# Conditioned adapter, causal tree-feature attention and top-one expert layer over four batches

A Trainium2 kernel in raw Bass, and a series of changes to it. Each change is traced through the code, then its result is given.

The kernel walks one static list, `ORDER`, on five engines: a prologue that prepares weights and the first batches, then 12 attention units per batch with other steps placed in the gaps between them. Steps that need a PSUM work bank are numbered by `WORK` and alternate between `work[0]` and `work[1]`; the tensor engine fills a bank and increments `filled`, and the scalar or vector engine evicts it and increments `emptied` of that bank. Attention units use `s_ps` for scores, a four-slot `prob` ring for exponentials and `c_ps` for context and denominators, ordered by `scored`, `exped`, `masked`, `summed`, `added`, `closed` and `ctx_ready`. For each batch, `zT` and `zs` then produce routing scores, `zo` and `zoT` spread the chosen expert's coefficients, and `out` adds the result to `x_nat` and stores it. Several buffers are reused under those same counts: `x_t` has three batch slots, and `ex_t`, `tiles` and `zo_t` lie inside `wdec`.

## The inputs

The reference program's inputs, by name, type and shape:

~~~text
x: float32 [4, 512, 256]
cond_512: float32 [4, 128]
L0_cond_down_project: float32 [256, 64]
L0_cond_down_gamma: float32 [128, 64]
L0_cond_down_beta: float32 [128, 64]
L0_cond_up_project: float32 [64, 256]
L0_cond_up_gamma: float32 [128, 256]
L0_cond_up_beta: float32 [128, 256]
L0_attn_Wp: float32 [256, 40]
L0_attn_bp: float32 [40]
L0_attn_Wv: float32 [256, 256]
L0_attn_Wo: float32 [256, 256]
L0_cond2_W_dec: float32 [128, 7710]
L0_cond2_b_dec: float32 [7710]
L0_cond2_V: float32 [30, 256]
L0_ffn_gate_w: float32 [8, 256]
L0_ffn_expert_w: float32 [8, 256, 256]
~~~

## The kernel

This version passes the check below.

~~~python
from contextlib import ExitStack
import concourse.bass as bass
from concourse import mybir
F32 = mybir.dt.float32
F16 = mybir.dt.float16
ALU = mybir.AluOpType
ACT = mybir.ActivationFunctionType
AX_X = mybir.AxisListType.X
P = 128
B, T, D = 4, 512, 256
TT = T // P
DC = D // P
HD = 64
H, DEPTH = 8, 5
DH = D // H
NF = 2 ** DEPTH
HG = 4
NG = H // HG
K = 30
KP = 32
E = 8
CW = 2 * P
U_COLS = D * K // 4
U_PIECE = U_COLS // 4
UNITS = [(g, *u) for chunk in (((0, 0, 256, True, False), (1, 128, 128, True, True)),
                               ((0, 256, 256, False, False), (1, 256, 256, False, False), (2, 256, 256, True, False),
                                (3, 384, 128, True, True))) for g in range(NG) for u in chunk]
BU = len(UNITS)
ALL = B * BU
BC = 2 * NG
RING = 4
LONG = 4
def unit(u):
    return u // BU, UNITS[u % BU]
def diagonals(u):
    return sum(unit(i)[1][4] for i in range(u + 1))
def chunks(u):
    return sum(unit(i)[1][5] for i in range(u + 1))
def place(u):
    first = u
    while first % BU and not unit(first - 1)[1][5]:
        first -= 1
    return chunks(u) - unit(u)[1][5], u - first
def long(m):
    return m % BC >= NG
def longs(m):
    return sum(long(i) for i in range(m + 1))
def adds(u):
    return sum(long(place(i)[0]) and place(i)[1] > 0 for i in range(min(u + 1, ALL)))
ALL_T, FIRST, SECOND = (0, 1, 2, 3), (0, 1), (2, 3)
PROLOGUE = [("cond",), ("gdn", (0,)), ("xT", 0, 0), ("xT", 0, 1), ("gup", 0), ("down", 0), ("up", 0, 0), ("up", 0, 1),
            ("VL", 0, 0), ("VL", 0, 1), ("VL", 0, 2), ("VL", 0, 3), ("gdn", (1, 2, 3)), ("gup", 1), ("feat", 0),
            ("xT", 1, 0), ("gup", 2), ("xT", 1, 1), ("gup", 3), ("phi", 0, 0), ("down", 1), ("phi", 0, 1), ("wT",),
            ("up", 1, 0), ("up", 1, 1), ("woT",), ("U", 0), ("Q",), ("U", 1), ("U", 2), ("VL", 1, 0), ("U", 3),
            ("VL", 1, 1), ("eT", 0), ("VL", 1, 2), ("eT", 1), ("VL", 1, 3), ("eT", 2), ("feat", 1), ("ubT",),
            ("eT", 3), ("start",)]
def between(b):
    n1, n2, prv = b + 1, b + 2, b - 1
    gaps = [[] for _ in range(BU)]
    if n1 < B:
        gaps[0] += [("phi", n1, 0)]
        gaps[1] += [("phi", n1, 1)]
    if b == 0:
        gaps[0] += [("G", 0)]
        gaps[1] += [("eT", 4)]
        gaps[3] += [("eT", 5)]
        gaps[5] += [("eT", 6)]
        gaps[6] += [("eT", 7), ("Uadd",)]
        gaps[7] += [("G", 1)]
        gaps[9] += [("WoU",)]
    if prv >= 0:
        gaps[1] += [("zT", prv, ALL_T)]
        gaps[2] += [("zs", prv, ALL_T), ("zo", prv, 0)]
        gaps[3] += [("zo", prv, 1)]
        gaps[5] += [("zoT", prv, 0)]
        gaps[6] += [("out", prv, 0), ("zoT", prv, 1)]
        gaps[7] += [("out", prv, 1)]
        gaps[9] += [("out", prv, 2)]
        gaps[11] += [("out", prv, 3)]
    if n2 < B:
        gaps[2] += [("xT", n2, 0), ("xT", n2, 1)]
        gaps[3] += [("down", n2)]
        gaps[4] += [("up", n2, 0), ("up", n2, 1)]
        gaps[8] += [("VL", n2, 0), ("VL", n2, 1)]
        gaps[10] += [("VL", n2, 2), ("VL", n2, 3)]
        gaps[11] += [("feat", n2)]
    if b == B - 1:
        gaps[7] += [("zT", b, FIRST)]
        gaps[8] += [("zs", b, FIRST), ("zo", b, 0)]
        gaps[10] += [("zoT", b, 0), ("out", b, 0)]
        gaps[11] += [("out", b, 1)]
    return gaps
ORDER = list(PROLOGUE)
_open = []
for _b in range(B):
    for _i, _gap in enumerate(between(_b)):
        _u = _b * BU + _i
        ORDER += [("unit", _u)] + _open
        _m = place(_u)[0]
        _open = [("den", _m)] if UNITS[_i][5] and long(_m) else []
        ORDER += _gap
ORDER += _open + [("zT", B - 1, SECOND), ("zs", B - 1, SECOND), ("zo", B - 1, 1), ("zoT", B - 1, 1),
                  ("out", B - 1, 2), ("out", B - 1, 3)]
NO_BANK = ("unit", "den", "start", "Uadd", "feat", "zo")
WORK = {s: n for n, s in enumerate(s for s in ORDER if s[0] not in NO_BANK)}
def build(nc, x, cond, down_project, down_gamma, down_beta, up_project, up_gamma, up_beta, Wp, bp, Wv, Wo,
          W_dec, b_dec, V, gate_w, expert_w, out):
    with ExitStack() as ctx:
        def sb(name, shape, dt=F32):
            return ctx.enter_context(nc.sbuf_tensor(name, shape, dt))
        def ps(name, shape, dt=F32):
            return ctx.enter_context(nc.psum_tensor(name, shape, dt))
        def sem(name):
            return ctx.enter_context(nc.semaphore(name))
        x_nat = sb("x_nat", [P, B, TT, D])
        cond_nat = sb("cond_nat", [B, P])
        gam_dn = sb("gam_dn", [P, 2 * HD])
        gam_up = sb("gam_up", [P, 2 * D])
        dproj = sb("dproj", [P, DC, HD])
        uproj = sb("uproj", [P, D])
        w_vl = sb("w_vl", [P, DC, D + H * DEPTH])
        bp_b = sb("bp_b", [P, H * DEPTH])
        wo = sb("wo", [P, DC, D])
        wdec = sb("wdec", [P, (D + 1) * K])
        bdec = sb("bdec", [P, DC, K])
        bdec_row = sb("bdec_row", [B, K])
        v4 = sb("v4", [P, D])
        gate = sb("gate", [E, D])
        ex_nat = sb("ex_nat", [P, E, DC, D])
        ident = sb("ident", [P, P])
        level = sb("level", [P, HG, NF])
        level_d = sb("level_d", [P, HG * NF])
        rootc = sb("rootc", [P, 1])
        ones = sb("ones", [P, DH])
        rank8 = sb("rank8", [P, TT, E])
        cond_b = sb("cond_b", [P, B, P])
        cond_c = sb("cond_c", [P, KP])
        w_tmp = sb("w_tmp", [P, B * DC * HD])
        u_tmp = sb("u_tmp", [P, D])
        w_dn = sb("w_dn", [P, B, DC, HD])
        w_up = sb("w_up", [P, B, D])
        u_row = sb("u_row", [P, U_COLS + K])
        u_raw = sb("u_raw", [P, DC, B, K])
        u_w = sb("u_w", [P, DC, B, KP])
        ub_row = sb("ub_row", [B, TT, KP])
        ub_col = sb("ub_col", [P, B])
        wt = sb("wt", [P, DC * P + DC * E])
        wo_t = sb("wo_t", [P, DC, D])
        wo_u = sb("wo_u", [P, DC, B * KP])
        q_bd = sb("q_bd", [P, TT, E])
        ex_t = wdec[:, 0:E * DC * D].rearrange("p (e c f) -> p e c f", e=E, c=DC)
        tiles = wdec[:, E * DC * D:E * DC * D + 2 * HG * CW].rearrange("p (i h q) -> p i h q", i=2, h=HG)
        gexp = sb("gexp", [P, 2, D])
        x_t = sb("x_t", [P, 3, DC, T])
        act_t = sb("act_t", [P, T // 2])
        h_t = sb("h_t", [P, DC, T])
        v_two = sb("v_two", [P, 2, TT, D])
        v_sb = [v_two[:, 0], v_two[:, 1], ex_nat[:, 0:2].rearrange("p e c d -> p (e c) d")]
        logit = sb("logit", [P, TT, H * DEPTH])
        sign = sb("sign", [P, TT * H, DEPTH])
        feat = sb("feat", [P, TT * H, NF])
        feat_h = sb("feat_h", [P, NG, 5 * T], F16)
        st = sb("st", [P, 2, NG, HG, 2 * T], F16)
        prob = sb("prob", [P, RING, HG, CW])
        rden = sb("rden", [P, CW])
        ctx_t = sb("ctx_t", [P, 2, NG, T])
        z_t = sb("z_t", [P, P])
        z_nat = sb("z_nat", [P, TT, KP])
        smax = sb("smax", [P, TT])
        kmax = sb("kmax", [P, TT])
        hit = sb("hit", [P, TT, E])
        key = sb("key", [P, TT, E])
        pick = sb("pick", [P, TT, E])
        zo = sb("zo", [P, TT, E, KP])
        zo_t = wdec[:, E * DC * D + 2 * HG * CW:E * DC * D + 2 * HG * CW + 2 * T].rearrange("p (c t) -> p c t", c=2)
        u_dram = nc.dram_tensor("u_scratch", (B, D * K), F32, kind="Internal").ap()
        s_ps = ps("s_ps", [P, 2, HG, CW])
        c_ps = [ps(f"c_ps{i}", [P, 2 * CW]) for i in range(2)]
        work = [ps(f"work{i}", [P, T]) for i in range(2)]
        ld_cond, ld_gdn, ld_gup, ld_dp, ld_up, ld_vl, ld_bp = [sem("ld_" + n) for n in
                                                             ("cond", "gdn", "gup", "dp", "up", "vl", "bp")]
        ld_wo, ld_wdec, ld_bdec, ld_v, ld_gate, ld_ex = [sem("ld_" + n) for n in
                                                         ("wo", "wdec", "bdec", "v", "gate", "ex")]
        ld_x = [sem(f"ld_x{b}") for b in range(B)]
        v_zero = sem("v_zero")
        ident_ready = sem("ident_ready")
        consts = sem("consts")
        rootc_ready = sem("rootc_ready")
        cond_ready = sem("cond_ready")
        wdn_ready = sem("wdn_ready")
        wup_ready = sem("wup_ready")
        filled = sem("filled")
        emptied = [sem(f"emptied{i}") for i in range(2)]
        logit_ready = sem("logit_ready")
        sign_ready = sem("sign_ready")
        feat_ready = sem("feat_ready")
        stacked = [sem(f"stacked{b}") for b in range(B)]
        high_ready = sem("high_ready")
        copies_ready = sem("copies_ready")
        halves_ready = sem("halves_ready")
        scored = sem("scored")
        exped = sem("exped")
        masked = sem("masked")
        summed = sem("summed")
        added = sem("added")
        closed = sem("closed")
        ctx_ready = sem("ctx_ready")
        u_rows = sem("u_rows")
        u_stored = sem("u_stored")
        u_moved = sem("u_moved")
        u_ready = sem("u_ready")
        zo_ready = sem("zo_ready")
        chain_v = sem("chain_v")
        chain_p = sem("chain_p")
        stored = sem("stored")
        def full(eng, step):
            eng.wait_ge(filled, WORK[step] + 1)
        def done(eng, step):
            eng.wait_ge(emptied[WORK[step] % 2], WORK[step] // 2 + 1)
        def bank(step):
            return work[WORK[step] % 2]
        def empty(step):
            return emptied[WORK[step] % 2]
        block = ctx.enter_context(nc.Block())
        @block.sync
        def _(sp):
            sp.dma_start(cond_nat[:], cond).then_inc(ld_cond, 16)
            sp.dma_start(gam_dn[:, 0:HD], down_gamma).then_inc(ld_gdn, 16)
            sp.dma_start(gam_dn[:, HD:2 * HD], down_beta).then_inc(ld_gdn, 16)
            sp.dma_start(x_nat[:, 0], x[0].rearrange("(t p) d -> p t d", p=P)).then_inc(ld_x[0], 16)
            sp.dma_start(w_vl[:, :, 0:D], Wv.rearrange("(c p) n -> p c n", p=P)).then_inc(ld_vl, 16)
            sp.dma_start(w_vl[:, :, D:], Wp.rearrange("(c p) n -> p c n", p=P)).then_inc(ld_vl, 16)
            sp.dma_start(x_nat[:, 1], x[1].rearrange("(t p) d -> p t d", p=P)).then_inc(ld_x[1], 16)
            sp.dma_start(wdec[:], W_dec).then_inc(ld_wdec, 16)
            sp.dma_start(ex_nat[:], expert_w.rearrange("e (c p) h -> p e c h", p=P)).then_inc(ld_ex, 16)
            for s in ORDER:
                if s[0] == "phi" and s[2] == NG - 1:
                    b = s[1]
                    sp.wait_ge(copies_ready, NG * (b + 1))
                    sp.wait_ge(halves_ready, NG * (b + 1))
                    if b >= 2:
                        sp.wait_ge(scored, BU * (b - 1))
                    for q, pair in enumerate((0, 1, 3, 2)):
                        for h in range(HG):
                            sp.dma_start(st[NF * q:NF * (q + 1), b % 2, :, h, :],
                                         feat_h[NF * h:NF * (h + 1), :, T * pair:T * (pair + 2)]
                                         ).then_inc(stacked[b], 16)
                    if b + 2 < B:
                        sp.dma_start(x_nat[:, b + 2], x[b + 2].rearrange("(t p) d -> p t d", p=P)
                                     ).then_inc(ld_x[b + 2], 16)
                elif s == ("U", 3):
                    done(sp, s)
                    for j in range(4):
                        sp.dma_start(u_dram[:, U_COLS * j:U_COLS * (j + 1)], u_row[KP * j:KP * j + B, 0:U_COLS]
                                     ).then_inc(u_stored, 16)
                    sp.wait_ge(u_stored, 16 * 4)
                    for c in range(DC):
                        sp.dma_start(u_raw[:, c], u_dram[:, P * K * c:P * K * (c + 1)].rearrange(
                            "b (p k) -> p b k", k=K)).then_inc(u_moved, 16)
                elif s[0] == "out":
                    _, b, t = s
                    done(sp, s)
                    sp.dma_start(out[b, P * t:P * (t + 1), :], x_nat[:, b, t, :]).then_inc(stored, 16)
            sp.wait_ge(stored, 16 * TT * B)
        @block.gpsimd
        def _(pool):
            nc.gpsimd.memset(ident[:], 0.0).then_inc(chain_p, 1)
            pool.wait_ge(chain_p, 1)
            nc.gpsimd.affine_select(out=ident[:], in_=ident[:], compare_op=ALU.not_equal, fill=1.0, base=0,
                                    pattern=[[-1, P]], channel_multiplier=1).then_inc(ident_ready, 1)
            nc.gpsimd.memset(v4[:], 0.0).then_inc(v_zero, 1)
            for m in range(DEPTH + 1):
                lo, hi = (0, 1) if m == 0 else (2 ** (m - 1), 2 ** m)
                c = (2.0 ** (1 - max(m, 1)) - 2.0 ** -DEPTH) / DEPTH
                nc.gpsimd.memset(level[:, :, lo:hi], c ** 0.5)
            for e in range(E):
                nc.gpsimd.memset(rank8[:, :, e:e + 1], float(E - e))
            nc.gpsimd.memset(feat[:, :, 0:1], 1.0)
            nc.gpsimd.memset(ones[:], 1.0)
            nc.gpsimd.memset(q_bd[:], 0.0)
            nc.gpsimd.memset(u_w[:], 0.0)
            nc.gpsimd.memset(ub_row[:], 0.0).then_inc(consts, 1)
            pool.wait_ge(v_zero, 1)
            pool.dma_start(bp_b[:], bp.rearrange("(a n) -> a n", a=1).broadcast_to([P, H * DEPTH])
                           ).then_inc(ld_bp, 16)
            pool.dma_start(wo[:], Wo.rearrange("(c p) n -> p c n", p=P)).then_inc(ld_wo, 16)
            for j in range(4):
                pool.dma_start(v4[KP * j:KP * j + K, :], V).then_inc(ld_v, 16)
            pool.dma_start(gate[:], gate_w).then_inc(ld_gate, 16)
            pool.dma_start(bdec[:], b_dec[0:D * K].rearrange("(c p k) -> p c k", p=P, k=K)).then_inc(ld_bdec, 16)
            pool.dma_start(bdec_row[:], b_dec[D * K:].rearrange("(a k) -> a k", a=1).broadcast_to([B, K])
                           ).then_inc(ld_bdec, 16)
            for s in ORDER:
                if s == ("start",) or s[0] == "unit":
                    for u in (0, 1) if s == ("start",) else (s[1] + 2,):
                        if u < ALL and unit(u)[1][4]:
                            pool.wait_ge(exped, u + 1)
                            tri = prob[:, u % RING, :, 0:P]
                            nc.gpsimd.affine_select(out=tri, in_=tri, compare_op=ALU.is_ge, fill=0.0, base=0,
                                                    pattern=[[0, HG], [1, P]], channel_multiplier=-1
                                                    ).then_inc(masked, 1)
                elif s[0] == "zo":
                    _, b, hf = s
                    done(pool, ("zs", b, ALL_T if b < B - 1 else SECOND if hf else FIRST))
                    for t in (2 * hf, 2 * hf + 1):
                        ins = nc.gpsimd.tensor_tensor(zo[:, t], z_nat[:, t:t + 1, :].broadcast_to([P, E, KP]),
                                                      pick[:, t, :].unsqueeze(2).broadcast_to([P, E, KP]), ALU.mult)
                    ins.then_inc(zo_ready, 1)
        @block.scalar
        def _(act):
            act.dma_start(gam_up[:, 0:D], up_gamma).then_inc(ld_gup, 16)
            act.dma_start(gam_up[:, D:2 * D], up_beta).then_inc(ld_gup, 16)
            act.dma_start(dproj[:], down_project.rearrange("(c p) n -> p c n", p=P)).then_inc(ld_dp, 16)
            act.dma_start(uproj[0:HD, :], up_project).then_inc(ld_up, 16)
            act.dma_start(uproj[HD:2 * HD, :], up_project).then_inc(ld_up, 16)
            for s in ORDER:
                if s == ("start",) or s[0] == "unit":
                    for u in (0, 1) if s == ("start",) else (s[1] + 2,):
                        if u < ALL:
                            n = unit(u)[1][3]
                            act.wait_ge(scored, u + 1)
                            if u >= RING:
                                act.wait_ge(summed, u - RING + 1)
                                if adds(u - RING + 1):
                                    act.wait_ge(added, adds(u - RING + (place(u - RING)[1] == 0)))
                            nc.scalar.activation(prob[:, u % RING, :, 0:n], s_ps[:, u % 2, :, 0:n],
                                                 ACT.Exp).then_inc(exped, 1)
                elif s[0] == "xT":
                    full(act, s)
                    nc.scalar.copy(x_t[:, s[1] % 3, s[2], :], bank(s)[:]).then_inc(empty(s), 1)
                elif s[0] == "VL":
                    _, b, t = s
                    full(act, s)
                    act.wait_ge(logit_ready, TT * b + t + 1)
                    nc.scalar.copy(v_sb[b % 3][:, t, :], bank(s)[:, 0:D]).then_inc(empty(s), 1)
                    if t == TT - 1:
                        if b >= 1:
                            act.wait_ge(feat_ready, b)
                        nc.scalar.activation(sign[:], logit[:].rearrange("p t (h l) -> p (t h) l", l=DEPTH),
                                             ACT.Tanh, scale=0.5).then_inc(sign_ready, 1)
                elif s[0] == "phi":
                    _, b, g = s
                    slots = feat_h[:, g, :].rearrange("p (n t) -> p n t", t=T)
                    if b == 0 and g == 0:
                        act.wait_ge(rootc_ready, 1)
                    full(act, s)
                    if b >= 1:
                        act.wait_ge(stacked[b - 1], 16 * 4 * HG)
                    nc.scalar.activation(slots[:, 0, :], bank(s)[:], ACT.Copy, scale=rootc[:]).then_inc(high_ready, 1)
                    act.wait_ge(high_ready, NG * b + g + 1)
                    nc.scalar.copy(slots[:, 1, :], slots[:, 0, :])
                    nc.scalar.copy(slots[:, 4, :], slots[:, 0, :]).then_inc(copies_ready, 1)
                elif s[0] == "wT":
                    full(act, s)
                    nc.scalar.copy(wt[:], bank(s)[:, 0:DC * (P + E)]).then_inc(empty(s), 1)
                elif s[0] == "woT":
                    full(act, s)
                    nc.scalar.copy(wo_t[:].rearrange("p c n -> p (c n)"), bank(s)[:]).then_inc(empty(s), 1)
                elif s[0] == "eT":
                    full(act, s)
                    nc.scalar.copy(ex_t[:, s[1]].rearrange("p c n -> p (c n)"), bank(s)[:]).then_inc(empty(s), 1)
                elif s[0] == "zoT":
                    full(act, s)
                    nc.scalar.copy(zo_t[:, :, CW * s[2]:CW * (s[2] + 1)], bank(s)[:].rearrange("p (e t) -> p e t", e=2)
                                   ).then_inc(empty(s), 1)
        @block.vector
        def _(dve):
            links = [0]
            def link(ins):
                links[0] += 1
                ins.then_inc(chain_v, 1)
                dve.wait_ge(chain_v, links[0])
            def normalise(m):
                b, g, half = m // BC, m % NG, m % BC // NG
                if m >= 1:
                    dve.wait_ge(ctx_ready, m)
                link(nc.vector.reciprocal(rden[:], c_ps[m % 2][:, CW:2 * CW]))
                nc.vector.tensor_tensor(ctx_t[:, b % 2, g, CW * half:CW * (half + 1)], c_ps[m % 2][:, 0:CW], rden[:],
                                        ALU.mult).then_inc(ctx_ready, 1)
            dve.wait_ge(consts, 1)
            dve.wait_ge(ident_ready, 1)
            link(nc.vector.tensor_tensor(level_d[:], level[:].rearrange("p h f -> p (h f)"), ident[:], ALU.mult))
            nc.vector.reduce_sum(rootc[:], level_d[:], AX_X).then_inc(rootc_ready, 1)
            nc.vector.memset(cond_c[:], 0.0)
            for s in ORDER:
                kind = s[0]
                if kind == "cond":
                    full(dve, s)
                    link(nc.vector.tensor_copy(cond_b[:], bank(s)[:, 0:B].unsqueeze(2).broadcast_to([P, B, P])))
                    nc.vector.tensor_copy(cond_c[:, 0:B], bank(s)[:, 0:B]).then_inc(empty(s), 1)
                elif kind == "gdn":
                    g = bank(s)[:].rearrange("p (b n) -> p b n", b=B)
                    w3 = w_tmp[:].rearrange("p (b c n) -> p b c n", b=B, c=DC)
                    dve.wait_ge(ld_dp, 16)
                    full(dve, s)
                    for b in s[1]:
                        ins = nc.vector.tensor_tensor(w3[:, b], dproj[:],
                                                      g[:, b:b + 1, 0:HD].broadcast_to([P, DC, HD]), ALU.mult)
                    link(ins)
                    for b in s[1]:
                        ins = nc.vector.tensor_tensor(w_dn[:, b], w3[:, b],
                                                      g[:, b:b + 1, HD:2 * HD].broadcast_to([P, DC, HD]), ALU.add)
                    ins.then_inc(empty(s), 1)
                elif kind == "gup":
                    b = s[1]
                    dve.wait_ge(ld_up, 32)
                    full(dve, s)
                    link(nc.vector.tensor_tensor(u_tmp[:], uproj[:], bank(s)[:, 0:D], ALU.mult))
                    nc.vector.tensor_tensor(w_up[:, b, :], u_tmp[:], bank(s)[:, D:2 * D], ALU.add
                                            ).then_inc(empty(s), 1)
                elif kind == "down":
                    full(dve, s)
                    nc.vector.tensor_scalar(act_t[:], bank(s)[:, 0:T // 2], 0.0, None, ALU.max
                                            ).then_inc(empty(s), 1)
                elif kind == "up":
                    _, b, j = s
                    full(dve, s)
                    half = slice(T // 2 * j, T // 2 * (j + 1))
                    nc.vector.tensor_tensor(h_t[:, :, half], bank(s)[:].rearrange("p (c t) -> p c t", c=DC),
                                            x_t[:, b % 3, :, half], ALU.add).then_inc(empty(s), 1)
                elif kind == "VL":
                    _, b, t = s
                    if t == 0:
                        dve.wait_ge(ld_bp, 16)
                        if b >= 1:
                            dve.wait_ge(sign_ready, b)
                    full(dve, s)
                    nc.vector.tensor_tensor(logit[:, t, :], bank(s)[:, D:D + H * DEPTH], bp_b[:], ALU.add
                                            ).then_inc(logit_ready, 1)
                elif kind == "phi":
                    _, b, g = s
                    slots = feat_h[:, g, :].rearrange("p (n t) -> p n t", t=T)
                    dve.wait_ge(high_ready, NG * b + g + 1)
                    nc.vector.scalar_tensor_tensor(out=slots[:, 2, :], in0=bank(s)[:], scalar=rootc[:],
                                                   in1=slots[:, 0, :], op0=ALU.mult, op1=ALU.subtract
                                                   ).then_inc(empty(s), 1)
                    done(dve, s)
                    nc.vector.tensor_copy(slots[:, 3, :], slots[:, 2, :]).then_inc(halves_ready, 1)
                elif kind == "Q":
                    full(dve, s)
                    for j in range(TT):
                        ins = nc.vector.tensor_copy(q_bd[KP * j:KP * j + KP, j, :], bank(s)[KP * j:KP * j + KP, 0:E])
                    ins.then_inc(empty(s), 1)
                elif kind == "U":
                    m = s[1]
                    if m == 3:
                        dve.wait_ge(ld_bdec, 32)
                        full(dve, s)
                        nc.vector.tensor_tensor(ub_row[:, :, 0:K],
                                                bank(s)[0:B, U_PIECE:U_PIECE + K].unsqueeze(1).broadcast_to([B, TT, K]),
                                                bdec_row[:].unsqueeze(1).broadcast_to([B, TT, K]), ALU.add)
                    full(dve, s)
                    nc.vector.tensor_copy(u_row[:, U_PIECE * m:U_PIECE * (m + 1)], bank(s)[:, 0:U_PIECE]
                                          ).then_inc(empty(s), 1)
                elif kind == "ubT":
                    full(dve, s)
                    nc.vector.tensor_copy(ub_col[:], bank(s)[:, 0:B]).then_inc(empty(s), 1)
                elif kind == "Uadd":
                    dve.wait_ge(u_moved, 16 * DC)
                    for c in range(DC):
                        ins = nc.vector.tensor_tensor(u_w[:, c, :, 0:K], u_raw[:, c],
                                                      bdec[:, c:c + 1, :].broadcast_to([P, B, K]), ALU.add)
                    ins.then_inc(u_ready, 1)
                elif kind == "WoU":
                    full(dve, s)
                    nc.vector.tensor_copy(wo_u[:].rearrange("p c n -> p (c n)"), bank(s)[:, 0:DC * P]
                                          ).then_inc(empty(s), 1)
                elif kind == "G":
                    full(dve, s)
                    nc.vector.tensor_tensor(gexp[:, s[1], :], bank(s)[:, 0:D], v4[:], ALU.add
                                            ).then_inc(empty(s), 1)
                elif kind == "start":
                    pass
                elif kind == "unit":
                    u = s[1]
                    m, i = place(u)
                    if not long(m) and unit(u)[1][5]:
                        dve.wait_ge(summed, u + 1)
                        normalise(m)
                    v = u + 1
                    if v < ALL and long(place(v)[0]) and place(v)[1] > 0:
                        m, i = place(v)
                        _, (_, _, _, n, diagonal, _) = unit(v)
                        dve.wait_ge(exped, v + 1)
                        if diagonal:
                            dve.wait_ge(masked, diagonals(v))
                        if i > 1:
                            dve.wait_ge(added, adds(v) - 1)
                        acc = tiles[:, m % 2, :, CW - n:CW]
                        other = prob[:, (v - 1) % RING, :, 0:n] if i == 1 else acc
                        nc.vector.tensor_tensor(acc, other, prob[:, v % RING, :, 0:n], ALU.add).then_inc(added, 1)
                elif kind == "den":
                    dve.wait_ge(closed, longs(s[1]))
                    normalise(s[1])
                elif kind == "zT":
                    _, b, ts = s
                    rows = slice(KP * ts[0], KP * (ts[-1] + 1))
                    full(dve, s)
                    nc.vector.tensor_scalar(z_t[rows, :], bank(s)[rows, 0:P], ub_col[rows, b:b + 1], None, ALU.add
                                            ).then_inc(empty(s), 1)
                elif kind == "zs":
                    _, b, ts = s
                    nt = len(ts)
                    span = slice(ts[0], ts[-1] + 1)
                    sc = bank(s)[:, P:P + nt * E].rearrange("p (t e) -> p t e", e=E)
                    full(dve, s)
                    if b >= 1:
                        dve.wait_ge(zo_ready, 2 * b)
                    nc.vector.tensor_copy(z_nat[:, span, :].rearrange("p t k -> p (t k)"), bank(s)[:, 0:KP * nt])
                    link(nc.vector.reduce_max(smax[:, span], sc, AX_X))
                    link(nc.vector.tensor_tensor(hit[:, span], sc,
                                                 smax[:, span].unsqueeze(2).broadcast_to([P, nt, E]), ALU.is_ge))
                    link(nc.vector.tensor_tensor(key[:, span], hit[:, span], rank8[:, span], ALU.mult))
                    link(nc.vector.reduce_max(kmax[:, span], key[:, span], AX_X))
                    nc.vector.tensor_tensor(pick[:, span], key[:, span],
                                            kmax[:, span].unsqueeze(2).broadcast_to([P, nt, E]),
                                            ALU.is_equal).then_inc(empty(s), 1)
                elif kind == "out":
                    _, b, t = s
                    full(dve, s)
                    nc.vector.tensor_tensor(x_nat[:, b, t, :], bank(s)[:, 0:D], x_nat[:, b, t, :], ALU.add
                                            ).then_inc(empty(s), 1)
                elif kind == "feat":
                    b = s[1]
                    dve.wait_ge(sign_ready, b + 1)
                    if b >= 1:
                        full(dve, ("phi", b - 1, NG - 1))
                    link(nc.vector.tensor_copy(feat[:, :, 1:2], sign[:, :, 0:1]))
                    for i in range(1, DEPTH):
                        n = 2 ** i
                        ins = nc.vector.tensor_tensor(feat[:, :, n:2 * n], feat[:, :, 0:n],
                                                      sign[:, :, i:i + 1].broadcast_to([P, TT * H, n]), ALU.mult)
                        if i < DEPTH - 1:
                            link(ins)
                    ins.then_inc(feat_ready, 1)
        @block.tensor
        def _(pe):
            def mm(o, w, r, start=True, stop=True):
                return nc.tensor.matmul(o, w, r, start=start, stop=stop, skip_group_check=True)
            def scores(u):
                b, (g, kt, q0, n, _, _) = unit(u)
                if u % BU == 0:
                    pe.wait_ge(stacked[b], 16 * 4 * HG)
                if u >= 2:
                    pe.wait_ge(exped, u - 1)
                for h in range(HG):
                    ins = mm(s_ps[:, u % 2, h, 0:n],
                             st[:, b % 2, g, h, P * kt:P * (kt + 1)], st[:, b % 2, g, h, T + q0:T + q0 + n])
                ins.then_inc(scored, 1)
            def context(u):
                b, (g, kt, q0, n, diagonal, last) = unit(u)
                m, _ = place(u)
                if diagonal:
                    pe.wait_ge(masked, diagonals(u))
                pe.wait_ge(exped, u + 1)
                if kt == 0:
                    if m >= 2:
                        pe.wait_ge(ctx_ready, m - 1)
                    if u % BU == 0:
                        done(pe, ("VL", b, TT - 1))
                lo = q0 % CW
                for h in range(HG):
                    ins = mm(c_ps[m % 2][DH * h:DH * (h + 1), lo:lo + n],
                             v_sb[b % 3][:, kt, DH * (HG * g + h):DH * (HG * g + h + 1)], prob[:, u % RING, h, 0:n],
                             start=(kt == 0), stop=last)
                if not long(m):
                    for h in range(HG):
                        ins = mm(c_ps[m % 2][DH * h:DH * (h + 1), CW + lo:CW + lo + n], ones[:],
                                 prob[:, u % RING, h, 0:n], start=False, stop=last)
                ins.then_inc(summed, 1)
            def denominators(m):
                pe.wait_ge(added, (LONG - 1) * longs(m))
                for h in range(HG):
                    ins = mm(c_ps[m % 2][DH * h:DH * (h + 1), CW:2 * CW], ones[:], tiles[:, m % 2, h, :], start=False)
                ins.then_inc(closed, 1)
            pe.wait_ge(ident_ready, 1)
            for s in ORDER:
                kind = s[0]
                if kind == "start":
                    pe.wait_ge(consts, 1)
                    scores(0)
                    scores(1)
                    continue
                if kind == "unit":
                    context(s[1])
                    if s[1] + 2 < ALL:
                        scores(s[1] + 2)
                    continue
                if kind == "den":
                    denominators(s[1])
                    continue
                if kind in NO_BANK:
                    continue
                n = WORK[s]
                o = bank(s)
                if n >= 2:
                    pe.wait_ge(emptied[n % 2], n // 2)
                if kind == "cond":
                    pe.wait_ge(ld_cond, 16)
                    ins = nc.tensor.transpose(o[:, 0:B], cond_nat[:], ident[0:B, 0:B])
                elif kind == "gdn":
                    done(pe, ("cond",))
                    pe.wait_ge(ld_gdn, 32)
                    for b in s[1]:
                        ins = mm(o[:, P * b:P * (b + 1)], cond_b[:, b, :], gam_dn[:])
                elif kind == "gup":
                    if s[1] == 0:
                        pe.wait_ge(ld_gup, 32)
                    ins = mm(o[:], cond_b[:, s[1], :], gam_up[:])
                elif kind == "xT":
                    _, b, c = s
                    if c == 0:
                        pe.wait_ge(ld_x[b], 16)
                    for t in range(TT):
                        ins = nc.tensor.transpose(o[:, P * t:P * (t + 1)], x_nat[:, b, t, P * c:P * (c + 1)], ident[:])
                elif kind == "down":
                    b = s[1]
                    if b <= 1:
                        done(pe, ("gdn", (0,) if b == 0 else (1, 2, 3)))
                    for c in range(DC):
                        done(pe, ("xT", b, c))
                    for c in range(DC):
                        for j in range(2):
                            ins = mm(o[HD * j:HD * (j + 1), 0:T // 2], w_dn[:, b, c, :],
                                     x_t[:, b % 3, c, T // 2 * j:T // 2 * (j + 1)], start=(c == 0), stop=(c == DC - 1))
                elif kind == "up":
                    _, b, j = s
                    if j == 0:
                        done(pe, ("gup", b))
                        done(pe, ("down", b))
                    for c in range(DC):
                        ins = mm(o[:, T // 2 * c:T // 2 * (c + 1)], w_up[HD * j:HD * (j + 1), b, P * c:P * (c + 1)],
                                 act_t[HD * j:HD * (j + 1), :])
                elif kind == "VL":
                    _, b, t = s
                    if t == 0:
                        if b == 0:
                            pe.wait_ge(ld_vl, 32)
                        done(pe, ("up", b, 0))
                        done(pe, ("up", b, 1))
                    for c in range(DC):
                        ins = mm(o[:, 0:D + H * DEPTH], h_t[:, c, P * t:P * (t + 1)], w_vl[:, c, :],
                                 start=(c == 0), stop=(c == DC - 1))
                elif kind == "phi":
                    _, b, g = s
                    pe.wait_ge(feat_ready, b + 1)
                    for t in range(TT):
                        ins = nc.tensor.transpose(
                            o[:, P * t:P * (t + 1)],
                            feat[:, H * t + HG * g:H * t + HG * (g + 1), :].rearrange("p h f -> p (h f)"), ident[:])
                elif kind == "wT":
                    pe.wait_ge(ld_v, 16 * 4)
                    pe.wait_ge(ld_gate, 16)
                    for c in range(DC):
                        nc.tensor.transpose(o[:, P * c:P * (c + 1)], v4[:, P * c:P * (c + 1)], ident[:])
                        ins = nc.tensor.transpose(o[:, DC * P + E * c:DC * P + E * (c + 1)],
                                                  gate[:, P * c:P * (c + 1)], ident[0:E, 0:E])
                elif kind == "woT":
                    pe.wait_ge(ld_wo, 16)
                    for d in range(DC):
                        for c in range(DC):
                            ins = nc.tensor.transpose(o[:, D * d + P * c:D * d + P * (c + 1)],
                                                      wo[:, c, P * d:P * (d + 1)], ident[:])
                elif kind == "Q":
                    done(pe, ("wT",))
                    for c in range(DC):
                        ins = mm(o[:, 0:E], wt[:, P * c:P * (c + 1)], wt[:, DC * P + E * c:DC * P + E * (c + 1)],
                                 start=(c == 0), stop=(c == DC - 1))
                elif kind == "U":
                    m = s[1]
                    if m == 0:
                        pe.wait_ge(ld_wdec, 16)
                    for j in range(4):
                        lo = U_COLS * j + U_PIECE * m
                        ins = mm(o[KP * j:KP * (j + 1), 0:U_PIECE], cond_c[:], wdec[:, lo:lo + U_PIECE])
                    if m == 3:
                        ins = mm(o[0:KP, U_PIECE:U_PIECE + K], cond_c[:], wdec[:, D * K:(D + 1) * K])
                elif kind == "ubT":
                    done(pe, ("U", 3))
                    ins = nc.tensor.transpose(o[:, 0:B], ub_row[:].rearrange("b j k -> b (j k)"), ident[0:B, 0:B])
                elif kind == "WoU":
                    pe.wait_ge(u_ready, 1)
                    done(pe, ("woT",))
                    for c in range(DC):
                        for d in range(DC):
                            ins = mm(o[:, P * c:P * (c + 1)], wo_t[:, d, P * c:P * (c + 1)],
                                     u_w[:, d].rearrange("p b k -> p (b k)"), start=(d == 0), stop=(d == DC - 1))
                elif kind == "eT":
                    e = s[1]
                    if e == 0:
                        pe.wait_ge(ld_ex, 16)
                    for hc in range(DC):
                        for fc in range(DC):
                            ins = nc.tensor.transpose(o[:, D * hc + P * fc:D * hc + P * (fc + 1)],
                                                      ex_nat[:, e, fc, P * hc:P * (hc + 1)], ident[:])
                elif kind == "G":
                    for e in range(4):
                        done(pe, ("eT", 4 * s[1] + e))
                    for hc in range(DC):
                        for j in range(4):
                            ins = mm(o[KP * j:KP * (j + 1), 0:D], wt[:, P * hc:P * hc + KP],
                                     ex_t[:, 4 * s[1] + j, hc, :], start=(hc == 0), stop=(hc == DC - 1))
                elif kind == "zT":
                    _, b, ts = s
                    if b == 0:
                        done(pe, ("ubT",))
                        done(pe, ("WoU",))
                    pe.wait_ge(ctx_ready, BC * b + (NG if ts == FIRST else BC))
                    for c in range(2 * DC):
                        for t in ts:
                            tok = slice(P * t, P * (t + 1))
                            w = u_w[:, c, b, :] if c < DC else wo_u[:, c - DC, KP * b:KP * (b + 1)]
                            r = x_t[:, b % 3, c, tok] if c < DC else ctx_t[:, b % 2, c - DC, tok]
                            ins = mm(o[KP * t:KP * (t + 1), 0:P], w, r, start=(c == 0), stop=(c == 2 * DC - 1))
                elif kind == "zs":
                    _, b, ts = s
                    done(pe, ("zT", b, ts))
                    if b == 0:
                        done(pe, ("Q",))
                    rows = slice(KP * ts[0], KP * (ts[-1] + 1))
                    nc.tensor.transpose(o[:, 0:KP * len(ts)], z_t[rows, :], ident[rows, rows])
                    ins = mm(o[:, P:P + len(ts) * E], z_t[rows, :],
                             q_bd[rows, ts[0]:ts[-1] + 1].rearrange("p t e -> p (t e)"))
                elif kind == "zoT":
                    _, b, hf = s
                    pe.wait_ge(zo_ready, 2 * b + hf + 1)
                    for e in range(2):
                        for i in range(2):
                            ins = nc.tensor.transpose(
                                o[:, CW * e + P * i:CW * e + P * (i + 1)],
                                zo[:, 2 * hf + i, 4 * e:4 * e + 4, :].rearrange("p e k -> p (e k)"), ident[:])
                elif kind == "out":
                    _, b, t = s
                    if b == 0 and t == 0:
                        done(pe, ("G", 0))
                        done(pe, ("G", 1))
                    tok = slice(P * t, P * (t + 1))
                    for c in range(2 * DC):
                        if c == DC:
                            done(pe, ("zoT", b, t // 2))
                        w = ctx_t[:, b % 2, c, tok] if c < DC else zo_t[:, c - DC, tok]
                        r = wo[:, c, :] if c < DC else gexp[:, c - DC, :]
                        ins = mm(o[:, 0:D], w, r, start=(c == 0), stop=(c == 2 * DC - 1))
                ins.then_inc(filled, 1)
NAMES = ["x", "cond_512", "L0_cond_down_project", "L0_cond_down_gamma", "L0_cond_down_beta", "L0_cond_up_project",
         "L0_cond_up_gamma", "L0_cond_up_beta", "L0_attn_Wp", "L0_attn_bp", "L0_attn_Wv", "L0_attn_Wo",
         "L0_cond2_W_dec", "L0_cond2_b_dec", "L0_cond2_V", "L0_ffn_gate_w", "L0_ffn_expert_w"]
def kernel(**inputs):
    import numpy as np
    import concourse.bacc as bacc
    from concourse.bass_utils import run_bass_kernel_spmd as run
    nc = bacc.Bacc("TRN2", target_bir_lowering=False, num_devices=1)
    arrays, args = {}, []
    for name in NAMES:
        a = np.ascontiguousarray(inputs[name])
        arrays["in_" + name] = a
        args.append(nc.dram_tensor("in_" + name, a.shape, mybir.dt.from_np(a.dtype), kind="ExternalInput").ap())
    args.append(nc.dram_tensor("out_x", (B, T, D), F32, kind="ExternalOutput").ap())
    build(nc, *args)
    return run(nc, [arrays], core_ids=[0]).results[0]["out_x"]
~~~

## The check

Each version is built for the chip and then run in the instruction-level simulator with its race detector on. The run must end, and the outputs must be finite and agree with the reference within bounds. A version can fail by a data race (a PSUM bank conflict among them), a semaphore race, a deadlock, NaN or inf, wrong values, a read of memory that it has not written, or a refusal by the build. The simulator fills memory that was never written with NaN and refuses most reads of bytes that still belong to an earlier tile.

## Change 1, to the kernel above

~~~diff
--- before.py
+++ after.py
@@ -359,6 +359,14 @@
                 elif s[0] == "eT":
                     full(act, s)
                     nc.scalar.copy(ex_t[:, s[1]].rearrange("p c n -> p (c n)"), bank(s)[:]).then_inc(empty(s), 1)
+                elif s[0] == "zT":
+                    _, b, ts = s
+                    rows = slice(KP * ts[0], KP * (ts[-1] + 1))
+                    if b == 0:
+                        done(act, ("ubT",))
+                    full(act, s)
+                    nc.scalar.activation(z_t[rows, :], bank(s)[rows, 0:P], ACT.Identity, bias=ub_col[rows, b:b + 1]
+                                         ).then_inc(empty(s), 1)
                 elif s[0] == "zoT":
                     full(act, s)
                     nc.scalar.copy(zo_t[:, :, CW * s[2]:CW * (s[2] + 1)], bank(s)[:].rearrange("p (e t) -> p e t", e=2)
@@ -492,12 +500,6 @@
                 elif kind == "den":
                     dve.wait_ge(closed, longs(s[1]))
                     normalise(s[1])
-                elif kind == "zT":
-                    _, b, ts = s
-                    rows = slice(KP * ts[0], KP * (ts[-1] + 1))
-                    full(dve, s)
-                    nc.vector.tensor_scalar(z_t[rows, :], bank(s)[rows, 0:P], ub_col[rows, b:b + 1], None, ALU.add
-                                            ).then_inc(empty(s), 1)
                 elif kind == "zs":
                     _, b, ts = s
                     nt = len(ts)
~~~

The change moves the `zT` eviction, which adds `ub_col` and writes `z_t`, from the vector engine to the scalar engine as an `ACT.Identity` activation with a bias, and adds a wait on `ubT` for batch 0. Two things are to be checked: whether `ub_col` has landed before the scalar engine reads it, and whether each `zT` overwrites `z_t` only after the previous batch's `zs` has read it.

`ubT` is bank step 37, so its vector copy into `ub_col` increments `emptied[1]`, and `done(act, ("ubT",))` waits for 37 // 2 + 1 = 19. The odd steps 1 to 37 number 19, and the tensor engine fills step n only behind `pe.wait_ge(emptied[n % 2], n // 2)`, so the nineteenth increment belongs to `ubT`. The scalar engine therefore reads a finished `ub_col` in batch 0, and its later `zT` steps stand behind the same wait.

`zs` of batch 0 is step 60: its transpose and `mm` read `z_t` and bring `filled` to 61. The next `zT`, of batch 1, is step 78, and its eviction waits for `filled` at 79. The page "TensorE: Matmul & The Clock Gate" of the Trainium skill states that matmuls complete in program order, so those reads are over. Each later `zT` also follows the previous `zs` in `ORDER`, and the halves of batch 3 write rows 0 to 63 and 64 to 127. In the other direction, `done(pe, ("zT", b, ts))` holds `zs` until the activation has written `z_t`.

Verdict: it passes the check.

Result: the version passed the check.

## Change 2, on top of change 1

~~~diff
--- before.py
+++ after.py
@@ -48,12 +48,11 @@
 def adds(u):
     return sum(long(place(i)[0]) and place(i)[1] > 0 for i in range(min(u + 1, ALL)))
 ALL_T, FIRST, SECOND = (0, 1, 2, 3), (0, 1), (2, 3)
-PROLOGUE = [("cond",), ("gdn", (0,)), ("xT", 0, 0), ("xT", 0, 1), ("gup", 0), ("down", 0), ("up", 0, 0), ("up", 0, 1),
-            ("VL", 0, 0), ("VL", 0, 1), ("VL", 0, 2), ("VL", 0, 3), ("gdn", (1, 2, 3)), ("gup", 1), ("feat", 0),
-            ("xT", 1, 0), ("gup", 2), ("xT", 1, 1), ("gup", 3), ("phi", 0, 0), ("down", 1), ("phi", 0, 1), ("wT",),
-            ("up", 1, 0), ("up", 1, 1), ("woT",), ("U", 0), ("Q",), ("U", 1), ("U", 2), ("VL", 1, 0), ("U", 3),
-            ("VL", 1, 1), ("eT", 0), ("VL", 1, 2), ("eT", 1), ("VL", 1, 3), ("eT", 2), ("feat", 1), ("ubT",),
-            ("eT", 3), ("start",)]
+PROLOGUE = [("xT", 0, 0), ("xT", 0, 1), ("cond",), ("gdn", (0,)), ("gup", 0), ("down", 0), ("up", 0, 0), ("up", 0, 1),
+            ("VL", 0, 0), ("VL", 0, 1), ("VL", 0, 2), ("VL", 0, 3), ("feat", 0), ("xT", 1, 0), ("xT", 1, 1),
+            ("phi", 0, 0), ("phi", 0, 1), ("gdn", (1, 2, 3)), ("gup", 1), ("wT",), ("down", 1), ("gup", 2), ("woT",),
+            ("up", 1, 0), ("up", 1, 1), ("gup", 3), ("U", 0), ("Q",), ("U", 1), ("VL", 1, 0), ("U", 2), ("VL", 1, 1),
+            ("U", 3), ("VL", 1, 2), ("eT", 0), ("VL", 1, 3), ("eT", 1), ("feat", 1), ("ubT",), ("start",)]
 def between(b):
     n1, n2, prv = b + 1, b + 2, b - 1
     gaps = [[] for _ in range(BU)]
@@ -61,34 +60,35 @@
         gaps[0] += [("phi", n1, 0)]
         gaps[1] += [("phi", n1, 1)]
     if b == 0:
-        gaps[0] += [("G", 0)]
-        gaps[1] += [("eT", 4)]
-        gaps[3] += [("eT", 5)]
-        gaps[5] += [("eT", 6)]
-        gaps[6] += [("eT", 7), ("Uadd",)]
-        gaps[7] += [("G", 1)]
-        gaps[9] += [("WoU",)]
+        gaps[0] += [("eT", 2)]
+        gaps[1] += [("eT", 3)]
+        gaps[2] += [("G", 0)]
+        gaps[3] += [("eT", 4)]
+        gaps[5] += [("eT", 5)]
+        gaps[6] += [("eT", 6), ("Uadd",)]
+        gaps[7] += [("WoU",), ("eT", 7)]
+        gaps[9] += [("G", 1)]
     if prv >= 0:
-        gaps[1] += [("zT", prv, ALL_T)]
-        gaps[2] += [("zs", prv, ALL_T), ("zo", prv, 0)]
-        gaps[3] += [("zo", prv, 1)]
+        gaps[2] += [("zT", prv, ALL_T)]
+        gaps[3] += [("zs", prv, ALL_T), ("zo", prv, 0)]
+        gaps[4] += [("zo", prv, 1)]
         gaps[5] += [("zoT", prv, 0)]
         gaps[6] += [("out", prv, 0), ("zoT", prv, 1)]
         gaps[7] += [("out", prv, 1)]
         gaps[9] += [("out", prv, 2)]
         gaps[11] += [("out", prv, 3)]
     if n2 < B:
-        gaps[2] += [("xT", n2, 0), ("xT", n2, 1)]
-        gaps[3] += [("down", n2)]
-        gaps[4] += [("up", n2, 0), ("up", n2, 1)]
+        gaps[2] += [("xT", n2, 0)]
+        gaps[3] += [("xT", n2, 1)]
+        gaps[4] += [("down", n2)]
+        gaps[5] += [("up", n2, 0), ("up", n2, 1)]
         gaps[8] += [("VL", n2, 0), ("VL", n2, 1)]
         gaps[10] += [("VL", n2, 2), ("VL", n2, 3)]
         gaps[11] += [("feat", n2)]
     if b == B - 1:
-        gaps[7] += [("zT", b, FIRST)]
-        gaps[8] += [("zs", b, FIRST), ("zo", b, 0)]
-        gaps[10] += [("zoT", b, 0), ("out", b, 0)]
-        gaps[11] += [("out", b, 1)]
+        gaps[8] += [("zT", b, FIRST)]
+        gaps[9] += [("zs", b, FIRST), ("zo", b, 0)]
+        gaps[10] += [("zoT", b, 0)]
     return gaps
 ORDER = list(PROLOGUE)
 _open = []
@@ -99,8 +99,8 @@
         _m = place(_u)[0]
         _open = [("den", _m)] if UNITS[_i][5] and long(_m) else []
         ORDER += _gap
-ORDER += _open + [("zT", B - 1, SECOND), ("zs", B - 1, SECOND), ("zo", B - 1, 1), ("zoT", B - 1, 1),
-                  ("out", B - 1, 2), ("out", B - 1, 3)]
+ORDER += _open + [("out", B - 1, 0), ("zT", B - 1, SECOND), ("zs", B - 1, SECOND), ("zo", B - 1, 1),
+                  ("out", B - 1, 1), ("zoT", B - 1, 1), ("out", B - 1, 2), ("out", B - 1, 3)]
 NO_BANK = ("unit", "den", "start", "Uadd", "feat", "zo")
 WORK = {s: n for n, s in enumerate(s for s in ORDER if s[0] not in NO_BANK)}
 def build(nc, x, cond, down_project, down_gamma, down_beta, up_project, up_gamma, up_beta, Wp, bp, Wv, Wo,
@@ -224,10 +224,9 @@
         block = ctx.enter_context(nc.Block())
         @block.sync
         def _(sp):
-            sp.dma_start(cond_nat[:], cond).then_inc(ld_cond, 16)
+            sp.dma_start(x_nat[:, 0], x[0].rearrange("(t p) d -> p t d", p=P)).then_inc(ld_x[0], 16)
             sp.dma_start(gam_dn[:, 0:HD], down_gamma).then_inc(ld_gdn, 16)
             sp.dma_start(gam_dn[:, HD:2 * HD], down_beta).then_inc(ld_gdn, 16)
-            sp.dma_start(x_nat[:, 0], x[0].rearrange("(t p) d -> p t d", p=P)).then_inc(ld_x[0], 16)
             sp.dma_start(w_vl[:, :, 0:D], Wv.rearrange("(c p) n -> p c n", p=P)).then_inc(ld_vl, 16)
             sp.dma_start(w_vl[:, :, D:], Wp.rearrange("(c p) n -> p c n", p=P)).then_inc(ld_vl, 16)
             sp.dma_start(x_nat[:, 1], x[1].rearrange("(t p) d -> p t d", p=P)).then_inc(ld_x[1], 16)
@@ -308,6 +307,7 @@
                     ins.then_inc(zo_ready, 1)
         @block.scalar
         def _(act):
+            act.dma_start(cond_nat[:], cond).then_inc(ld_cond, 16)
             act.dma_start(gam_up[:, 0:D], up_gamma).then_inc(ld_gup, 16)
             act.dma_start(gam_up[:, D:2 * D], up_beta).then_inc(ld_gup, 16)
             act.dma_start(dproj[:], down_project.rearrange("(c p) n -> p c n", p=P)).then_inc(ld_dp, 16)
@@ -500,6 +500,12 @@
                 elif kind == "den":
                     dve.wait_ge(closed, longs(s[1]))
                     normalise(s[1])
+                elif kind == "zT":
+                    _, b, ts = s
+                    rows = slice(KP * ts[0], KP * (ts[-1] + 1))
+                    full(dve, s)
+                    nc.vector.tensor_scalar(z_t[rows, :], bank(s)[rows, 0:P], ub_col[rows, b:b + 1], None, ALU.add
+                                            ).then_inc(empty(s), 1)
                 elif kind == "zs":
                     _, b, ts = s
                     nt = len(ts)
~~~

The change reorders the prologue, the gaps and the tail, moves the `cond_nat` load to the scalar queue, puts `x[0]` first on the sync queue, and adds a `zT` branch to the vector engine. Two things are to be checked: whether `x_t` is read by `zT` before `xT` refills its slot, and whether each `zT` step has one writer of `z_t` and one increment of `emptied`.

`zT` of batch 0 is step 59 and reads `x_t` slot 0. `("xT", 3, 0)`, which refills slot 3 % 3 = 0, is step 60 in the same gap. Its scalar copy waits for `filled` at 61, and matmuls complete in program order, so the reads that brought `filled` to 60 are over. This place holds.

The scalar body keeps the `zT` branch of the version it starts from, and the vector body now has one too. Both call `full` on step 59, so both wait for `filled` at 60 and then read `work[1]` over partitions 0 to 127. One increment releases both engines, and no wait separates the two reads. The page "PSUM — Partial Sum Buffer" of the Trainium skill says that two engines on one bank and quadrant at once collide, reads included, so a chip would be harmed.

Both branches also write `z_t` and add 1 to `emptied[1]`, taking it from 29 to 31, which is the count that step 63 needs, without step 61's eviction. That fault follows the reads, so the bank conflict is met first.

Verdict: it fails with a data race.

Result: the version failed with a data race.

~~~text
PsumBankConflict: PSUM bank conflict (core 0): DVE READ(work1) and the earlier Activation READ(work1) both use PSUM bank 7, partitions 0-31, and nothing orders them: the earlier instruction is Activation instruction #73 and engine DVE is only synchronized with Activation instructions through #69. Two engines may not access one 2048-byte PSUM bank within the same 32-partition quadrant at the same time, reads included and whether or not their bytes overlap (here partitions 0-127 on Activation and 0-127 on DVE): the bank is one single-ported RAM per partition and the hardware does not arbitrate. On trn2 the NEFF runs to completion and NRT reports TRAINIUM_NC_ERROR_TYPE_PSUM_COLLISION (NRT_EXEC_COMPLETED_WITH_ERR, code 1004), a colliding read can return corrupted data and a colliding Activation or DVE write is mostly dropped; measured for every pairing of a PE write, an Activation read or write and a DVE read or write in one block, clean across quadrants and across banks. Order the two with a semaphore wait, or put them on different banks. (neuron-cc's scheduler fences such pairs, in a pass concourse does not run; Tile serializes the accesses to each PSUM bank.)
[cut]
~~~

## Change 3, on top of change 1

~~~diff
--- before.py
+++ after.py
@@ -48,12 +48,11 @@
 def adds(u):
     return sum(long(place(i)[0]) and place(i)[1] > 0 for i in range(min(u + 1, ALL)))
 ALL_T, FIRST, SECOND = (0, 1, 2, 3), (0, 1), (2, 3)
-PROLOGUE = [("cond",), ("gdn", (0,)), ("xT", 0, 0), ("xT", 0, 1), ("gup", 0), ("down", 0), ("up", 0, 0), ("up", 0, 1),
-            ("VL", 0, 0), ("VL", 0, 1), ("VL", 0, 2), ("VL", 0, 3), ("gdn", (1, 2, 3)), ("gup", 1), ("feat", 0),
-            ("xT", 1, 0), ("gup", 2), ("xT", 1, 1), ("gup", 3), ("phi", 0, 0), ("down", 1), ("phi", 0, 1), ("wT",),
-            ("up", 1, 0), ("up", 1, 1), ("woT",), ("U", 0), ("Q",), ("U", 1), ("U", 2), ("VL", 1, 0), ("U", 3),
-            ("VL", 1, 1), ("eT", 0), ("VL", 1, 2), ("eT", 1), ("VL", 1, 3), ("eT", 2), ("feat", 1), ("ubT",),
-            ("eT", 3), ("start",)]
+PROLOGUE = [("xT", 0, 0), ("xT", 0, 1), ("cond",), ("gdn", (0,)), ("gup", 0), ("down", 0), ("up", 0, 0), ("up", 0, 1),
+            ("VL", 0, 0), ("VL", 0, 1), ("VL", 0, 2), ("VL", 0, 3), ("feat", 0), ("xT", 1, 0), ("xT", 1, 1),
+            ("phi", 0, 0), ("phi", 0, 1), ("gdn", (1, 2, 3)), ("gup", 1), ("wT",), ("down", 1), ("gup", 2), ("woT",),
+            ("up", 1, 0), ("up", 1, 1), ("gup", 3), ("U", 0), ("Q",), ("U", 1), ("VL", 1, 0), ("U", 2), ("VL", 1, 1),
+            ("U", 3), ("VL", 1, 2), ("eT", 0), ("VL", 1, 3), ("eT", 1), ("feat", 1), ("ubT",), ("start",)]
 def between(b):
     n1, n2, prv = b + 1, b + 2, b - 1
     gaps = [[] for _ in range(BU)]
@@ -61,34 +60,35 @@
         gaps[0] += [("phi", n1, 0)]
         gaps[1] += [("phi", n1, 1)]
     if b == 0:
-        gaps[0] += [("G", 0)]
-        gaps[1] += [("eT", 4)]
-        gaps[3] += [("eT", 5)]
-        gaps[5] += [("eT", 6)]
-        gaps[6] += [("eT", 7), ("Uadd",)]
-        gaps[7] += [("G", 1)]
-        gaps[9] += [("WoU",)]
+        gaps[0] += [("eT", 2)]
+        gaps[1] += [("eT", 3)]
+        gaps[2] += [("G", 0)]
+        gaps[3] += [("eT", 4)]
+        gaps[5] += [("eT", 5)]
+        gaps[6] += [("eT", 6), ("Uadd",)]
+        gaps[7] += [("WoU",), ("eT", 7)]
+        gaps[9] += [("G", 1)]
     if prv >= 0:
-        gaps[1] += [("zT", prv, ALL_T)]
-        gaps[2] += [("zs", prv, ALL_T), ("zo", prv, 0)]
-        gaps[3] += [("zo", prv, 1)]
+        gaps[2] += [("zT", prv, ALL_T)]
+        gaps[3] += [("zs", prv, ALL_T), ("zo", prv, 0)]
+        gaps[4] += [("zo", prv, 1)]
         gaps[5] += [("zoT", prv, 0)]
         gaps[6] += [("out", prv, 0), ("zoT", prv, 1)]
         gaps[7] += [("out", prv, 1)]
         gaps[9] += [("out", prv, 2)]
         gaps[11] += [("out", prv, 3)]
     if n2 < B:
-        gaps[2] += [("xT", n2, 0), ("xT", n2, 1)]
-        gaps[3] += [("down", n2)]
-        gaps[4] += [("up", n2, 0), ("up", n2, 1)]
+        gaps[2] += [("xT", n2, 0)]
+        gaps[3] += [("xT", n2, 1)]
+        gaps[4] += [("down", n2)]
+        gaps[5] += [("up", n2, 0), ("up", n2, 1)]
         gaps[8] += [("VL", n2, 0), ("VL", n2, 1)]
         gaps[10] += [("VL", n2, 2), ("VL", n2, 3)]
         gaps[11] += [("feat", n2)]
     if b == B - 1:
-        gaps[7] += [("zT", b, FIRST)]
-        gaps[8] += [("zs", b, FIRST), ("zo", b, 0)]
-        gaps[10] += [("zoT", b, 0), ("out", b, 0)]
-        gaps[11] += [("out", b, 1)]
+        gaps[8] += [("zT", b, FIRST)]
+        gaps[9] += [("zs", b, FIRST), ("zo", b, 0)]
+        gaps[10] += [("zoT", b, 0)]
     return gaps
 ORDER = list(PROLOGUE)
 _open = []
@@ -99,8 +99,8 @@
         _m = place(_u)[0]
         _open = [("den", _m)] if UNITS[_i][5] and long(_m) else []
         ORDER += _gap
-ORDER += _open + [("zT", B - 1, SECOND), ("zs", B - 1, SECOND), ("zo", B - 1, 1), ("zoT", B - 1, 1),
-                  ("out", B - 1, 2), ("out", B - 1, 3)]
+ORDER += _open + [("out", B - 1, 0), ("zT", B - 1, SECOND), ("zs", B - 1, SECOND), ("zo", B - 1, 1),
+                  ("out", B - 1, 1), ("zoT", B - 1, 1), ("out", B - 1, 2), ("out", B - 1, 3)]
 NO_BANK = ("unit", "den", "start", "Uadd", "feat", "zo")
 WORK = {s: n for n, s in enumerate(s for s in ORDER if s[0] not in NO_BANK)}
 def build(nc, x, cond, down_project, down_gamma, down_beta, up_project, up_gamma, up_beta, Wp, bp, Wv, Wo,
@@ -224,10 +224,9 @@
         block = ctx.enter_context(nc.Block())
         @block.sync
         def _(sp):
-            sp.dma_start(cond_nat[:], cond).then_inc(ld_cond, 16)
+            sp.dma_start(x_nat[:, 0], x[0].rearrange("(t p) d -> p t d", p=P)).then_inc(ld_x[0], 16)
             sp.dma_start(gam_dn[:, 0:HD], down_gamma).then_inc(ld_gdn, 16)
             sp.dma_start(gam_dn[:, HD:2 * HD], down_beta).then_inc(ld_gdn, 16)
-            sp.dma_start(x_nat[:, 0], x[0].rearrange("(t p) d -> p t d", p=P)).then_inc(ld_x[0], 16)
             sp.dma_start(w_vl[:, :, 0:D], Wv.rearrange("(c p) n -> p c n", p=P)).then_inc(ld_vl, 16)
             sp.dma_start(w_vl[:, :, D:], Wp.rearrange("(c p) n -> p c n", p=P)).then_inc(ld_vl, 16)
             sp.dma_start(x_nat[:, 1], x[1].rearrange("(t p) d -> p t d", p=P)).then_inc(ld_x[1], 16)
@@ -308,6 +307,7 @@
                     ins.then_inc(zo_ready, 1)
         @block.scalar
         def _(act):
+            act.dma_start(cond_nat[:], cond).then_inc(ld_cond, 16)
             act.dma_start(gam_up[:, 0:D], up_gamma).then_inc(ld_gup, 16)
             act.dma_start(gam_up[:, D:2 * D], up_beta).then_inc(ld_gup, 16)
             act.dma_start(dproj[:], down_project.rearrange("(c p) n -> p c n", p=P)).then_inc(ld_dp, 16)
~~~

The change reorders the prologue, the gaps and the tail, moves the `cond_nat` load from the sync queue to the scalar queue, and puts the `x[0]` load first on the sync queue. Two things are to be checked: whether `zT` has read its `x_t` slot before `xT` refills it in the same gap, and whether every `U` read of `wdec` precedes the `eT` copies into `ex_t`.

In `between`, the `prv` lines append before the `n2` lines, so gap 2 of batch 1 holds `("zT", 0, ALL_T)` as step 59 and then `("xT", 3, 0)` as step 60; `("xT", 3, 1)` is step 62. The `zT` matmuls read `x_t` slot 0, and both `xT` copies write slot 3 % 3 = 0. The scalar engine copies behind `full`, at `filled` 61 and 63. Matmuls complete in program order, so the reads that brought `filled` to 60 are over. In batches 2 and 3 `n2 < B` is false, so no slot is refilled there.

`ex_t` is columns 0 to 4095 of `wdec`, and the four `U` steps read columns 0 to 7709. They are steps 25, 27, 29 and 31, and the last brings `filled` to 32. The first copy into `ex_t`, `("eT", 0)`, is step 33 and waits for `filled` at 34; later `eT` steps wait for more.

`cond_nat` has a single load, on the scalar queue, and step 2 waits for `ld_cond` at 16. Step 0 waits for the one load of `x_nat[:, 0]`.

Verdict: it passes the check.

Result: the version passed the check.

## Change 4, on top of change 3

~~~diff
--- before.py
+++ after.py
@@ -359,14 +359,6 @@
                 elif s[0] == "eT":
                     full(act, s)
                     nc.scalar.copy(ex_t[:, s[1]].rearrange("p c n -> p (c n)"), bank(s)[:]).then_inc(empty(s), 1)
-                elif s[0] == "zT":
-                    _, b, ts = s
-                    rows = slice(KP * ts[0], KP * (ts[-1] + 1))
-                    if b == 0:
-                        done(act, ("ubT",))
-                    full(act, s)
-                    nc.scalar.activation(z_t[rows, :], bank(s)[rows, 0:P], ACT.Identity, bias=ub_col[rows, b:b + 1]
-                                         ).then_inc(empty(s), 1)
                 elif s[0] == "zoT":
                     full(act, s)
                     nc.scalar.copy(zo_t[:, :, CW * s[2]:CW * (s[2] + 1)], bank(s)[:].rearrange("p (e t) -> p e t", e=2)
@@ -500,6 +492,12 @@
                 elif kind == "den":
                     dve.wait_ge(closed, longs(s[1]))
                     normalise(s[1])
+                elif kind == "zT":
+                    _, b, ts = s
+                    rows = slice(KP * ts[0], KP * (ts[-1] + 1))
+                    full(dve, s)
+                    nc.vector.tensor_scalar(z_t[rows, :], bank(s)[rows, 0:P], ub_col[rows, b:b + 1], None, ALU.add
+                                            ).then_inc(empty(s), 1)
                 elif kind == "zs":
                     _, b, ts = s
                     nt = len(ts)
~~~

The change moves the `zT` eviction from the scalar engine back to the vector engine as a `tensor_scalar` add of `ub_col`, without the explicit wait on `ubT`. Two things are to be checked: whether the write of `ub_col` is ordered before the vector engine's scalar-operand read of it, and whether `z_t` is overwritten only after the tensor engine has finished the previous batch's `zs`.

`ubT` is step 36, and its vector `tensor_copy` into `ub_col` increments `emptied[0]`. The even steps 0 to 36 number 19, and `done(pe, ("ubT",))` in the `zT` step of batch 0 holds the tensor engine until `emptied[0]` is 19. Only then do the matmuls of step 59 run, and the last brings `filled` to 60. The vector engine's `full(dve, s)` waits for that 60 before `tensor_scalar` reads `ub_col[rows, b:b + 1]`. Write and read are on one engine, and a semaphore chain through the tensor engine orders them. Later batches wait for a larger `filled`.

`zs` of batch 0 is step 61, and its reads of `z_t` bring `filled` to 62. `zT` of batch 1 is step 78 and waits for 79; since matmuls complete in program order, those reads are over. The next pairs, as counts of `filled`, are 80 before 87 and 88 before 93. In batch 3 the halves use rows 0 to 63 and 64 to 127. The scalar branch is removed, so each `zT` gets one increment of `emptied`, which `done(pe, ("zT", b, ts))` waits for before `zs` reads.

Verdict: it passes the check.

Result: the version passed the check.
